# A change to a kernel

A Trainium2 kernel in Tile for eight cores. Each change is traced through the code before it is run; then its result is given, and at the end why.

## The inputs

From the reference program:

~~~python
kernel_name = 'mk_recurrent_d1_jaxref_r4_507147'
~~~

The reference program's inputs, by name, type and shape, before any split over the cores:

~~~text
L0_attn_x: bfloat16 [8, 1024, 256]
L0_attn_input_weights: bfloat16 [256, 256]
L0_attn_xis: bfloat16 [256]
L0_attn_proj_matrix: bfloat16 [256, 256]
L0_ffn_w1_w: bfloat16 [1024, 256]
L0_ffn_w1_s: bfloat16 [1024]
L0_ffn_w2_w: bfloat16 [1024, 256]
L0_ffn_w2_s: bfloat16 [1024]
L0_ffn_h1_w: bfloat16 [1024, 1024]
L0_ffn_h1_s: bfloat16 [1024]
L0_ffn_h2_w: bfloat16 [1024, 1024]
L0_ffn_h2_s: bfloat16 [1024]
L0_ffn_w3_w: bfloat16 [256, 1024]
L0_ffn_w3_s: bfloat16 [256]
~~~

## The kernel

This version passes the check below.

~~~python
import math
import concourse.bass as bass
from concourse import mybir
from concourse.libnrt import logical_to_physical_core_id
from concourse.masks import make_identity
from concourse.replica_groups import get_dma_mask_from_physical
BF = mybir.dt.bfloat16
F32 = mybir.dt.float32
ACT = mybir.ActivationFunctionType
ALU = mybir.AluOpType
ET = mybir.EngineType
CORES = ("core_a", "core_b", "hbm")
CHUNKS = [[0, 1], [2, 3], [4], [5], [6], [7]]
XI = [[0, 1, 2, 3], [4, 6, 5, 7]]
A11, A12, NA22, S1, S2, S3, S4 = range(7)
def input_shard_spec():
    return {
        "L0_attn_x": (CORES, None, None),
        "L0_ffn_h1_w": (("core_a", "core_b"), "hbm"),
        "L0_ffn_h2_w": (("core_a", "core_b"), "hbm"),
        "L0_ffn_h2_s": (("core_a", "core_b"),),
        "L0_ffn_w3_w": (None, CORES),
        "L0_attn_input_weights": (CORES, None),
    }
def kernel(tc, ins, outs):
    nc = tc.nc
    x, out = ins["L0_attn_x"], outs[0]
    w1, w2 = ins["L0_ffn_w1_w"], ins["L0_ffn_w2_w"]
    h1w, h2w, w3 = ins["L0_ffn_h1_w"], ins["L0_ffn_h2_w"], ins["L0_ffn_w3_w"]
    xis = ins["L0_attn_xis"]
    V, G, S, PE = nc.vector, nc.gpsimd, nc.scalar, nc.tensor
    with (
        tc.sbuf_pool(name="const", bufs=1) as cp,
        tc.sbuf_pool(name="work", bufs=2) as wp,
        tc.psum_pool(name="ps", bufs=8) as pp,
    ):
        def ps_f32():
            return pp.tile([128, 512], F32, name="ps", tag="ps")
        def ps_bf():
            return pp.tile([128, 1024], BF, name="psb", tag="ps")
        def flat(ap):
            return ap.rearrange("p a b -> p (a b)")
        ident = cp.tile([128, 128], BF, name="ident")
        x_sb = cp.tile([128, 8, 256], BF, name="x_sb")
        w12_sb = cp.tile([128, 8, 512], BF, name="w12_sb", tag="hB0")
        w12v = w12_sb[:].rearrange("p (a b) n -> p a (b n)", a=4)
        w1_sb, w2_sb = (w12v[:, q, :].rearrange("p (t d) -> p t d", t=4) for q in (0, 1))
        w1T, w2T = (w12v[:, q, :].rearrange("p (k c) -> p k c", k=2) for q in (2, 3))
        wl_sb = cp.tile([128, 2, 128], BF, name="wl_sb")
        pj_sb = cp.tile([128, 512], BF, name="pj_sb")
        iw_sb = cp.tile([32, 256], BF, name="iw_sb")
        h1_sb = cp.tile([128, 1024], BF, name="h1_sb", tag="h1_sb")
        h2_sb = cp.tile([128, 1024], BF, name="h2_sb")
        w3_sb = cp.tile([128, 2, 128], BF, name="w3_sb")
        sca_sb = cp.tile([16, 128], BF, name="sca_sb")
        scb_sb = cp.tile([12, 128], BF, name="scb_sb")
        xis_bc = cp.tile([128, 256], BF, name="xis_bc")
        xv = x[0].rearrange("(p i) d -> p i d", i=8)
        w1v = w1.rearrange("(t p) d -> p t d", p=128)
        w2v = w2.rearrange("(t p) d -> p t d", p=128)
        nc.sync.dma_start(out=x_sb[:, 0:2, :], in_=xv[:, 0:2, :])
        S.dma_start(out=x_sb[:, 2:4, :], in_=xv[:, 2:4, :])
        nc.sync.dma_start(out=w1_sb[:, 0:4, :], in_=w1v[:, 0:4, :])
        S.dma_start(out=w2_sb[:, 0:4, :], in_=w2v[:, 0:4, :])
        S.dma_start(out=x_sb[:, 4:8, :], in_=xv[:, 4:8, :])
        pid = nc.sync.partition_id()
        for q, w in enumerate((w1, w2)):
            nc.sync.dma_start(out=wl_sb[:, q, :], in_=w[bass.ds((pid // 2) * 128 + 512, 128), bass.ds((pid % 2) * 128, 128)])
        nc.sync.dma_start(out=sca_sb[0:8, :], in_=ins["L0_ffn_w1_s"].rearrange("(t p) -> t p", p=128))
        nc.sync.dma_start(out=sca_sb[8:16, :], in_=ins["L0_ffn_w2_s"].rearrange("(t p) -> t p", p=128))
        def load_blocks(dst, src, bs=range(4)):
            sv = src.rearrange("(g c) (k b r) -> b c k g r", c=32, b=4, r=32)
            for b in bs:
                nc.sync.dma_start(
                    out=dst[32 * b : 32 * b + 32, :].rearrange("c (k g r) -> c k g r", r=32, k=sv.shape[2]),
                    in_=sv[b],
                )
        load_blocks(h1_sb, h1w)
        load_blocks(pj_sb, ins["L0_attn_proj_matrix"])
        nc.sync.dma_start(out=iw_sb[:], in_=ins["L0_attn_input_weights"][:, :])
        zero = cp.tile([128, 512], BF, name="zero", tag="zero")
        V.memset(zero[:], 0.0)
        make_identity(nc, ident[:])
        dummy = cp.tile([128, 1], F32, name="dummy")
        eps = cp.tile([128, 1], F32, name="eps")
        V.memset(eps[:], 1e-5)
        nmr = cp.tile([128, 4], F32, name="nmr")
        mhalf = cp.tile([128, 4], F32, name="mhalf")
        V.memset(mhalf[:], -0.5)
        S.activation(dummy[:], zero[:, 0:1], ACT.Sqrt)
        mineW = cp.tile([128, 256], BF, name="mineW")
        evW = cp.tile([128, 8, 256], BF, name="evW", tag="evW")
        pjT = cp.tile([128, 2, 256], BF, name="pjT")
        iwT = cp.tile([128, 2, 32], BF, name="iwT")
        mine = [cp.tile([128, 1792 + 320 * l], BF, name=f"mine{l}") for l in range(2)]
        ev = [cp.tile([128, 8, 1792 + 320 * l], BF, name=f"ev{l}") for l in range(2)]
        recv = [cp.tile([128, 7, 256 * len(c)], BF, name=f"recv{n}") for n, c in enumerate(CHUNKS)]
        sca = cp.tile([128, 16], F32, name="sca")
        scb = cp.tile([128, 12], F32, name="scb")
        bias2 = cp.tile([128, 2], F32, name="bias2")
        xn = cp.tile([128, 8, 512], BF, name="xn", tag="hB1")
        y_sb = [cp.tile([128, 256 * len(c)], BF, name=f"y{n}") for n, c in enumerate(CHUNKS)]
        xnT_all = cp.tile([128, 4, 512], BF, name="xnT", tag="xw")
        xnT = [xnT_all[:, 2 * g : 2 * g + 2, :] for g in range(2)]
        nbc = [cp.tile([128, 512], F32, name=f"nbc{g}", tag=f"nbc{g}") for g in range(2)]
        nhc = cp.tile([128, 2], F32, name="nhc")
        feat = [cp.tile([128, 2, 512], BF, name=f"feat{g}") for g in range(2)]
        s_sb = [cp.tile([128, 4, 256], BF, name=f"s{g}") for g in range(2)]
        hA = [cp.tile([128, 8, 512], BF, name=f"hA{g}", tag=f"hA{g}") for g in range(2)]
        def tr(ps_ap, in_ap):
            n = in_ap.shape[0]
            PE.transpose(ps_ap, in_ap, ident[:n, :n])
        mvs, rss = [], []
        sts = {}
        def ln_bn(t):
            sts[t] = wp.tile([128, 6], F32, name=f"st{t}", bufs=1)
            V.bn_stats(sts[t][:], x_sb[:, t, :])
        def ln_rstd(g, i0=0, i1=4, eng=S):
            if i0 == 0:
                mvs.append(cp.tile([128, 4, 2], F32, name=f"mv{g}"))
                rss.append(cp.tile([128, 4], F32, name=f"rs{g}"))
            for i in range(i0, i1):
                V.bn_aggr(mvs[g][:, i, :], sts[4 * g + i][:])
            if eng is S:
                S.activation(rss[g][:, i0:i1], mvs[g][:, i0:i1, 1], ACT.Sqrt, bias=eps[:])
            else:
                eng.tensor_scalar(rss[g][:, i0:i1], mvs[g][:, i0:i1, 1], 1e-5, None, ALU.add)
                eng.tensor_tensor(rss[g][:, i0:i1], rss[g][:, i0:i1], mhalf[:, i0:i1], ALU.pow)
        def ln_recip(g, i0=0, i1=4):
            V.reciprocal(rss[g][:, i0:i1], rss[g][:, i0:i1])
        def ln_norm(g, i, eng):
            mv, rs = mvs[g], rss[g]
            o, xi = xn[:, 4 * g + i, 0:256], x_sb[:, 4 * g + i, :]
            if eng is S:
                S.activation(o, xi, ACT.Identity, scale=rs[:, i : i + 1], bias=nmr[:, i : i + 1])
            else:
                eng.tensor_scalar(o, xi, mv[:, i, 0:1], rs[:, i : i + 1], ALU.subtract, ALU.mult)
        def xn_transpose(g, eng, i0=0, i1=4):
            n = i1 - i0
            ps = ps_bf()
            for i in range(n):
                for kt in range(2):
                    tr(ps[:, (kt * n + i) * 128 : (kt * n + i + 1) * 128],
                       xn[:, XI[g][i0 + i], kt * 128 : (kt + 1) * 128])
            o = xnT[g][:, :, i0 * 128 : i1 * 128]
            iv = ps[:, 0 : 256 * n].rearrange("p (a b) -> p a b", a=2)
            if eng is S:
                S.copy(o, iv)
            else:
                V.tensor_copy(o, iv)
        def w_transpose(src, dst):
            for h in range(2):
                ps = ps_bf()
                iv = ps[:, 0:512].rearrange("p (a b) -> p a b", a=2)
                for kt in range(2):
                    for i in range(2):
                        tr(iv[:, kt, i * 128 : (i + 1) * 128], src[:, 2 * h + i, kt * 128 : (kt + 1) * 128])
                S.copy(dst[:, :, 256 * h : 256 * h + 256], iv)
        def w_gather():
            ps = ps_bf()
            for q in range(2):
                tr(ps[:, q * 128 : (q + 1) * 128], wl_sb[:, q, :])
            V.tensor_copy(mineW[:], ps[:, 0:256])
            cc.remote_dma_broadcast_einops(evW[:], mineW[:], remote_sem=cc.sems[-1], repeat="R p f -> S p R f")
        raws = {}
        def h_transpose(l, src):
            ps = ps_bf()
            for k in range(4):
                for h in range(2):
                    o = (2 * k + h) * 128
                    tr(ps[:, o : o + 128], src[:, h, k * 128 : (k + 1) * 128])
            raws[l] = cp.tile([128, 1024], BF, name=f"raw{l}", tag="raw")
            V.tensor_copy(raws[l][:], ps[:])
        def h_pieces(l, eng):
            m = mine[l][:, 0:1792].rearrange("p (a b) -> p a b", a=7)
            def blkv(b):
                return m[:, b, :].rearrange("p (k c) -> p k c", k=2)
            rv = raws[l][:].rearrange("p (j c h r) -> p h c j r", j=2, c=2, h=2)
            a11, a12, a21, a22 = rv[:, 0, 0], rv[:, 0, 1], rv[:, 1, 0], rv[:, 1, 1]
            if l:
                eng.tensor_copy(blkv(A11), a11)
                eng.tensor_copy(blkv(A12), a12)
                eng.tensor_scalar(blkv(NA22), a22, -1.0, None, ALU.mult)
            else:
                S.copy(blkv(A11), a11)
                S.copy(blkv(A12), a12)
                S.mul(blkv(NA22), a22, -1.0)
            eng.tensor_tensor(blkv(S1), a21, a22, ALU.add)
            eng.tensor_tensor(blkv(S3), a11, a21, ALU.subtract)
            eng.tensor_tensor(blkv(S2), blkv(S1), a11, ALU.subtract)
            eng.tensor_tensor(blkv(S4), a12, blkv(S2), ALU.subtract)
        def stage1_mm(g, i):
            pab = ps_f32(), ps_f32()
            for q in range(2):
                for kt in range(2):
                    if i < 4:
                        w = (w1T, w2T)[q][:, kt, i * 128 : (i + 1) * 128]
                    else:
                        w = evW[:, 2 * i - 8 + kt, q * 128 : (q + 1) * 128]
                    PE.matmul(pab[q][:], w, xnT[g][:, kt, :], start=kt == 0, stop=kt == 1)
            return pab
        def stage1_half(i, pab, h):
            pab = pab or (ps_f32(), ps_f32())
            o = slice(256 * h, 256 * h + 256)
            for q in range(2):
                for kt in range(2):
                    PE.matmul(pab[q][:, o], (w1T, w2T)[q][:, kt, i * 128 : (i + 1) * 128], xnT[0][:, kt, o],
                              start=h == 0 and kt == 0, stop=kt == 1, skip_group_check=True)
            return pab
        def stage1_post(g, i, pab):
            pa, pb = pab
            sil = wp.tile([128, 512], F32, name="sil", bufs=2)
            S.activation(sil[:], pa[:], ACT.Silu, scale=sca[:, i : i + 1])
            V.scalar_tensor_tensor(hA[g][:, i, :], pb[:], sca[:, 8 + i : 9 + i], sil[:], ALU.mult, ALU.mult)
        def stage1_tile(g, i):
            stage1_post(g, i, stage1_mm(g, i))
        Ts = {}
        def t_tiles(key):
            Ts[key] = [wp.tile([128, 4, 256], BF, name=f"T{n}") for n in range(4)]
        def t_ops(key, src, k0):
            t1, t2, t3, t4 = (t[:, k0 : k0 + 2, :] for t in Ts[key])
            sv = src[:].rearrange("p (k h) n -> p h k n", h=2)[:, :, k0 : k0 + 2, :]
            b11, b12, b21, b22 = sv[:, 0, :, 0:256], sv[:, 0, :, 256:512], sv[:, 1, :, 0:256], sv[:, 1, :, 256:512]
            G.tensor_tensor(t1, b12, b11, ALU.subtract)
            G.tensor_tensor(t2, b22, t1, ALU.subtract)
            G.tensor_tensor(t3, b22, b12, ALU.subtract)
            G.tensor_tensor(t4, t2, b21, ALU.subtract)
        def unit(l, g, src, dst, key, ts, c0, w, fin=False, early=None, keep=None):
            n = len(ts)
            T1, T2, T3, T4 = (t[:, :, c0 : c0 + w] for t in Ts[key])
            sv = src[:].rearrange("p (k h) n -> p h k n", h=2)
            B11, B21 = sv[:, 0, :, c0 : c0 + w], sv[:, 1, :, c0 : c0 + w]
            B22 = sv[:, 1, :, 256 + c0 : 256 + c0 + w]
            P, Q, R, W = ps_f32(), ps_f32(), ps_f32(), ps_f32()
            e = ev[l][:, :, 0:1792].rearrange("p r (b k c) -> p r b k c", b=7, k=2)
            def mm(bank, blk, rhs, first, tis=None):
                for ti, t in enumerate(ts if tis is None else tis):
                    for kt in range(4):
                        PE.matmul(bank[:, ti * w : (ti + 1) * w], e[:, 2 * t + kt // 2, blk, kt % 2, :],
                                  rhs[:, kt, :], start=first and ti == 0 and kt == 0, stop=True,
                                  skip_group_check=True)
            def act(half, c, ap, tis=None):
                if l:
                    a, b = (0, n) if tis is None else (tis[0], tis[-1] + 1)
                    o = dst[:].rearrange("p (k h) n -> p h k n", h=2)[:, half, ts[a] : ts[b - 1] + 1, c + c0 : c + c0 + w]
                    S.activation(o, ap[:, a * w : b * w].rearrange("p (k n) -> p k n", k=b - a), ACT.Gelu)
                    return
                for ti, t in enumerate(ts):
                    if tis is None or ti in tis:
                        j = 2 * t + half
                        S.activation(dst[:, j, c + c0 : c + c0 + w], ap[:, ti * w : (ti + 1) * w], ACT.Gelu,
                                     scale=scb[:, j : j + 1])
            m1 = wp.tile([128, 512], F32, name="m1", bufs=1)
            u2 = wp.tile([128, 512], F32, name="u2")
            u3 = keep or wp.tile([128, 512], F32, name="u3", bufs=1)
            c22 = wp.tile([128, 512], F32, name="c22", bufs=1)
            mm(P, A11, B11, True)
            if fin:
                S.copy(m1[:], P[:])
            else:
                V.tensor_copy(m1[:], P[:])
            mm(Q, S2, T2, True)
            V.tensor_tensor(u2[:], Q[:], m1[:], ALU.add)
            if early:
                early()
            if fin:
                yield
            mm(P, A12, B21, False)
            act(0, 0, P)
            yield
            mm(Q, S3, T3, False)
            V.tensor_tensor(u3[:], Q[:], m1[:], ALU.add)
            yield
            parts = [(0, 2), (2, 3), (3, 4)] if fin else [(0, n)]
            def q22():
                mm(R, S1, T1, True)
                V.tensor_tensor(c22[:], R[:], u3[:], ALU.add)
                act(1, 256, c22)
                if fin:
                    V.tensor_tensor(u2[:], R[:], u2[:], ALU.add)
            def q21():
                mm(W, NA22, T4, True)
                c = wp.tile([128, 512], F32, name="m1", bufs=1) if fin else u3
                V.tensor_tensor(c[:], W[:], u3[:], ALU.add)
                act(1, 0, c)
            (q21 if fin else q22)()
            yield
            if fin:
                q22()
            elif not keep:
                q21()
            yield
            for a, b in parts:
                r = ps_f32() if fin else R
                mm(r, S4, B22, fin, ts[a:b])
                for h in range(1 if fin else 2):
                    k = b - a if fin else (b - a) // 2
                    o = a + h * k
                    V.tensor_tensor(u2[:, o * w : (o + k) * w], r[:, h * k * w : (h + 1) * k * w],
                                    u2[:, o * w : (o + k) * w], ALU.add)
                    act(0, 256, u2, range(o, o + k))
                if fin:
                    yield
        def quarter_left():
            sl = cp.tile([128, 4, 2, 2, 128], BF, name="sl", tag="evW")
            a11, a12, a21, a22 = quarter_blocks()
            V.tensor_tensor(sl[:, 0], a21, a22, ALU.add)
            V.tensor_tensor(sl[:, 1], sl[:, 0], a11, ALU.subtract)
            V.tensor_tensor(sl[:, 2], a11, a21, ALU.subtract)
            V.tensor_tensor(sl[:, 3], a12, sl[:, 1], ALU.subtract)
            return sl
        def quarter_blocks():
            e = ev[0][:, :, NA22 * 256 : NA22 * 256 + 256].rearrange(
                "p (i t j) (k c) -> p i j t k c", i=2, t=2, k=2)
            return e[:, 0, 0], e[:, 0, 1], e[:, 1, 0], e[:, 1, 1]
        def quarter_right(key, eng):
            tl = cp.tile([128, 4, 2, 128], BF, name="tl", tag="h1_sb")
            b11, b12, b21, b22 = quarter_tokens(key)
            eng.tensor_tensor(tl[:, 0], b12, b11, ALU.subtract)
            eng.tensor_tensor(tl[:, 1], b22, tl[:, 0], ALU.subtract)
            eng.tensor_tensor(tl[:, 2], b22, b12, ALU.subtract)
            eng.tensor_tensor(tl[:, 3], tl[:, 1], b21, ALU.subtract)
            return tl
        def quarter_tokens(key):
            t4 = Ts[key][3]
            return [t4[:, 2 * k : 2 * k + 2, 128 * j : 128 * j + 128] for k in range(2) for j in range(2)]
        def quarters(dst, key, sl, tl, us, fill):
            a11, a12, a21, a22 = quarter_blocks()
            b11, b12, b21, b22 = quarter_tokens(key)
            ta = cp.tile([128, 512], F32, name="qa", tag="nbc1")
            tb = wp.tile([128, 512], F32, name="c22", bufs=1)
            m1, u2, u3 = ta[:, 0:256], ta[:, 256:512], tb[:, 0:256]
            def mm(bank, lhs, rhs, first):
                for t in range(2):
                    for k in range(2):
                        PE.matmul(bank[:, t * 128 : (t + 1) * 128], lhs[:, t, k, :], rhs[:, k, :],
                                  start=first and t == 0 and k == 0, stop=True, skip_group_check=True)
            def v(ap):
                return ap.rearrange("p (t n) -> p t n", t=2)
            def uq(i, j):
                return v(us[i][:])[:, :, 128 * j : 128 * j + 128]
            def act(i, j):
                for t in range(2):
                    o = 4 * i + 2 * t + 1
                    S.activation(dst[:, o, 128 * j : 128 * j + 128], uq(i, j)[:, t, :], ACT.Gelu, scale=scb[:, o : o + 1])
            X, Y, Z, W = ps_f32(), ps_f32(), ps_f32(), ps_f32()
            mm(X, a11, b11, True)
            S.copy(m1, X[:, 0:256])
            mm(Y, sl[:, 1], tl[:, 1], True)
            V.tensor_tensor(u2, Y[:, 0:256], m1, ALU.add)
            mm(Z, sl[:, 0], tl[:, 0], True)
            mm(W, a22, tl[:, 3], True)
            fill()
            mm(X, a12, b21, False)
            V.tensor_tensor(uq(0, 0), v(X[:, 0:256]), uq(0, 0), ALU.add)
            act(0, 0)
            mm(Y, sl[:, 2], tl[:, 2], False)
            V.tensor_tensor(u3, Y[:, 0:256], m1, ALU.add)
            V.tensor_tensor(uq(1, 1), v(u3), uq(1, 1), ALU.add)
            V.tensor_tensor(uq(1, 1), v(Z[:, 0:256]), uq(1, 1), ALU.add)
            act(1, 1)
            def rest():
                mm(Z, sl[:, 3], b22, False)
                V.tensor_tensor(uq(1, 0), v(u3), uq(1, 0), ALU.add)
                V.tensor_tensor(uq(1, 0), uq(1, 0), v(W[:, 0:256]), ALU.subtract)
                act(1, 0)
                V.tensor_tensor(uq(0, 1), v(u2), uq(0, 1), ALU.add)
                V.tensor_tensor(uq(0, 1), v(Z[:, 0:256]), uq(0, 1), ALU.add)
                act(0, 1)
            return rest
        def run_keep(*a, early, keep):
            u = unit(*a, early=early, keep=keep)
            for _ in range(4):
                next(u)
            return lambda: next(u, None)
        def run(*a, mid=(), early=None):
            for n, _ in enumerate(unit(*a, early=early)):
                if n < len(mid):
                    mid[n]()
        def norms(g):
            nn = cp.tile([128, 4], F32, name=f"nn{g}")
            nd = tc.dram_tile([4, 128], F32, name=f"nd{g}")
            o, i0, i1 = nn[:], mvs[g][:, :, 1], rss[g][:]
            if g:
                o = o.rearrange("p (a b) -> p a b", a=2)
                i0, i1 = (i.rearrange("p (b a) -> p a b", a=2) for i in (i0, i1))
            G.tensor_tensor(o, i0, i1, ALU.mult)
            G.tensor_tensor(o, o, i1, ALU.mult)
            nc.sync.dma_start(out=nd[:].rearrange("i p -> p i"), in_=nn[:])
            return nd
        def feats(g):
            for r in range(2):
                ps = ps_f32()
                for kt in range(2):
                    PE.matmul(ps[:], pjT[:, kt, r * 128 : (r + 1) * 128], xnT[g][:, kt, :],
                              start=kt == 0, stop=kt == 1)
                V.scalar_tensor_tensor(ps[:], nbc[g][:], nhc[:, r : r + 1], ps[:], ALU.mult, ALU.add)
                S.activation(feat[g][:, r, :], ps[:], ACT.Exp, scale=scb[:, 8 + r : 9 + r])
        def attn(g):
            for t2 in range(2):
                ps = ps_f32()
                for t in range(2):
                    for r in range(2):
                        PE.matmul(ps[:, t * 256 : (t + 1) * 256],
                                  feat[g][:, r, (2 * t2 + t) * 128 : (2 * t2 + t + 1) * 128],
                                  ev[1][:, :, 2048 + 32 * r : 2080 + 32 * r], start=r == 0, stop=r == 1)
                V.tensor_copy(flat(s_sb[g][:, 2 * t2 : 2 * t2 + 2, :]), ps[:])
        EVEN, ODD = (0, 2, 4, 6), (1, 3, 5, 7)
        def last_mm(t, hsrc, ks, ps=None, d0=0, d1=256):
            first = ps is None
            if first:
                ps = ps_f32()
            for n, kt in enumerate(ks):
                PE.matmul(ps[:, d0:d1], hsrc[:, kt, t * 128 : (t + 1) * 128],
                          ev[1][:, kt, 1792 + d0 : 1792 + d1],
                          start=first and n == 0, stop=not first and n == len(ks) - 1, skip_group_check=True)
            return ps
        def last_th(ps, d0=0, d1=256):
            th = wp.tile([128, d1 - d0], F32, name=f"th{d1 - d0}")
            S.activation(th[:], ps[:, d0:d1], ACT.Tanh, scale=0.5)
            return th
        def last_qq(g, t, ps, th, d0=0, d1=256):
            qq = wp.tile([128, d1 - d0], F32, name=f"qq{d1 - d0}")
            V.tensor_tensor(qq[:], ps[:, d0:d1], s_sb[g][:, t, d0:d1], ALU.mult)
            return th, qq, d0, d1
        def last_a(g, t, ps, d0=0, d1=256):
            return last_qq(g, t, ps, last_th(ps, d0, d1), d0, d1)
        def last_b(g, t, tq):
            th, qq, d0, d1 = tq
            sg = wp.tile([128, d1 - d0], BF, name=f"sg{d1 - d0}")
            V.scalar_tensor_tensor(sg[:], th[:], 1.0, qq[:], ALU.add, ALU.mult)
            return sg, d0, d1
        def last_c(g, t, sgd):
            sg, d0, d1 = sgd
            tt = XI[g][t]
            n = next(n for n, c in enumerate(CHUNKS) if tt in c)
            o = CHUNKS[n].index(tt) * 256
            V.tensor_tensor(y_sb[n][:, o + d0 : o + d1], sg[:], x_sb[:, tt, d0:d1], ALU.add)
        def last2_a(g, tiles, hsrc):
            pss = [last_mm(t, hsrc, ODD, last_mm(t, hsrc, EVEN)) for t in tiles]
            return [last_a(g, t, ps) for t, ps in zip(tiles, pss)]
        def last2_b(g, tiles, tqs):
            sgs = [last_b(g, t, tq) for t, tq in zip(tiles, tqs)]
            for t, sg in zip(tiles, sgs):
                last_c(g, t, sg)
        def left_ops(key, src, k0, eng):
            s1, s2, s3, s4 = (t[:, k0 : k0 + 2, :] for t in Ts[key])
            sv = src[:].rearrange("p (k h) (i n) -> p i h k n", h=2, i=2)[:, :, :, k0 : k0 + 2, :]
            a11, a12, a21, a22 = sv[:, 0, 0], sv[:, 0, 1], sv[:, 1, 0], sv[:, 1, 1]
            eng.tensor_tensor(s1, a21, a22, ALU.add)
            eng.tensor_tensor(s2, s1, a11, ALU.subtract)
            G.tensor_tensor(s3, a11, a21, ALU.subtract)
            G.tensor_tensor(s4, a12, s2, ALU.subtract)
        def w3_quarters():
            wv = ev[1][:, :, 1792:2048].rearrange("p (k h) (c n) -> p h c k n", h=2, c=2)
            return wv[:, 0, 0], wv[:, 0, 1], wv[:, 1, 0], wv[:, 1, 1]
        def w3_ops():
            tw = cp.tile([128, 4, 4, 128], BF, name="tw", tag="xw")
            b11, b12, b21, b22 = w3_quarters()
            G.tensor_tensor(tw[:, 0], b12, b11, ALU.subtract)
            G.tensor_tensor(tw[:, 1], b22, tw[:, 0], ALU.subtract)
            G.tensor_tensor(tw[:, 2], b22, b12, ALU.subtract)
            G.tensor_tensor(tw[:, 3], tw[:, 1], b21, ALU.subtract)
            return tw
        def last_unit(key, src, tw):
            S1, S2, S3, S4 = (t[:] for t in Ts[key])
            sv = src[:].rearrange("p (k h) (i n) -> p i h k n", h=2, i=2)
            b11, b12, b21, b22 = w3_quarters()
            def mm(bank, lhs, rhs, first):
                for t in range(2):
                    for kt in range(4):
                        PE.matmul(bank[:, t * 128 : (t + 1) * 128], lhs[:, kt, t * 128 : (t + 1) * 128], rhs[:, kt, :],
                                  start=first and t == 0 and kt == 0, stop=True, skip_group_check=True)
            def post(i, k, c):
                def v(ap):
                    return ap.rearrange("p (t n) -> p t n", t=2)
                th = wp.tile([128, 256], F32, name="th256")
                S.activation(th[:], c, ACT.Tanh, scale=0.5)
                qq = wp.tile([128, 256], F32, name="qq256")
                sg = wp.tile([128, 256], BF, name="sg256")
                tt, dd = slice(2 * i, 2 * i + 2), slice(128 * k, 128 * k + 128)
                V.tensor_tensor(v(qq[:]), v(c), s_sb[0][:, tt, dd], ALU.mult)
                def rest():
                    V.scalar_tensor_tensor(sg[:], th[:], 1.0, qq[:], ALU.add, ALU.mult)
                    V.tensor_tensor(v(y_sb[i][:])[:, :, dd], v(sg[:]), x_sb[:, tt, dd], ALU.add)
                return rest
            P = ps_f32()
            tmp = [wp.tile([128, 512], F32, name="sil", bufs=2) for _ in range(2)]
            m1, u2, u3, c22 = (t[:, o : o + 256] for t in tmp for o in (0, 256))
            mm(P, sv[:, 0, 0], b11, True)
            S.copy(m1, P[:, 0:256])
            yield
            mm(P, sv[:, 0, 1], b21, False)
            rest = post(0, 0, P[:, 0:256])
            Q = ps_f32()
            mm(Q, S2, tw[:, 1], True)
            V.tensor_tensor(u2, Q[:, 0:256], m1, ALU.add)
            yield
            rest()
            mm(Q, S3, tw[:, 2], False)
            V.tensor_tensor(u3, Q[:, 0:256], m1, ALU.add)
            yield
            R = ps_f32()
            mm(R, S1, tw[:, 0], True)
            V.tensor_tensor(c22, R[:, 0:256], u3, ALU.add)
            rest = post(1, 1, c22)
            W = ps_f32()
            mm(W, sv[:, 1, 1], tw[:, 3], True)
            V.tensor_tensor(m1, u3, W[:, 0:256], ALU.subtract)
            rest()
            rest = post(1, 0, m1)
            yield
            mm(R, S4, b22, False)
            V.tensor_tensor(u2, R[:, 0:256], u2, ALU.add)
            rest()
            rest = post(0, 1, u2)
            yield
            rest()
        with tc.collective(
            replica_groups=[list(range(8))],
            shared_outs=[evW[:]] + [e[:] for e in ev] + [r[:] for r in recv],
            sems=3 + len(CHUNKS),
        ) as cc:
            def gather(l):
                cc.remote_dma_broadcast_einops(
                    ev[l][:], mine[l][:], remote_sem=cc.sems[l],
                    repeat="R p f -> S p R f",
                )
            def gather_wait(l):
                cc.wait_inc(cc.sems[l], 16, acquire=[ev[l][:]])
            def send(cs):
                for arm in tc.SwitchCoreId([ET.Pool]):
                    r = arm.logical % 8
                    dst = logical_to_physical_core_id(arm.logical - r, arm.node_id_4)
                    inc = 0
                    for q in range(1, 8):
                        src = logical_to_physical_core_id(arm.logical - r + q, arm.node_id_4)
                        inc += get_dma_mask_from_physical(src, dst).bit_count()
                    for c in cs:
                        if r:
                            cc.remote_dma(
                                recv[c][:, r - 1, :], y_sb[c][:], remote_sem=cc.sems[2 + c],
                                pid=dst % 8, routing_id=arm.pa.rid,
                                dma_engine_mask=get_dma_mask_from_physical(int(arm) % 128, dst),
                            )
                        else:
                            cc.wait_inc(cc.sems[2 + c], inc, acquire=[recv[c][:]])
            def store(cs):
                for own in (True, False):
                    for c in cs:
                        n = len(CHUNKS[c])
                        t0 = CHUNKS[c][0]
                        ov = out.rearrange("r (p i) d -> p r i d", i=8)[:, :, t0 : t0 + n, :]
                        if own:
                            nc.sync.dma_start(out=ov[:, 0], in_=y_sb[c][:].rearrange("p (i d) -> p i d", i=n),
                                              cond=pid == 0)
                        else:
                            nc.sync.dma_start(out=ov[:, 1:8],
                                              in_=recv[c][:].rearrange("p r (i d) -> p r i d", i=n),
                                              cond=pid == 0)
            with tc.manual_schedule(engines={ET.PE, ET.Activation, ET.DVE, ET.Pool}):
                ps = ps_f32()
                for i in range(7):
                    PE.matmul(ps[:], zero[:, 0:128], zero[:], start=True, stop=True)
                G.dma_start(out=scb_sb[0:8, :], in_=ins["L0_ffn_h1_s"].rearrange("(t p) -> t p", p=128))
                G.dma_start(out=scb_sb[8:10, :], in_=xis.rearrange("(t p) -> t p", p=128))
                G.dma_start(out=scb_sb[10:12, :], in_=ins["L0_ffn_w3_s"].rearrange("(t p) -> t p", p=128))
                G.dma_start(out=w3_sb[:], in_=w3.rearrange("(t p) k -> p t k", p=128))
                G.dma_start(out=xis_bc[:], in_=xis.rearrange("(o d) -> o d", o=1).to_broadcast([128, 256]))
                ln_bn(0)
                ln_bn(1)
                ln_rstd(0, 0, 2)
                ln_bn(2)
                ln_bn(3)
                ln_rstd(0, 2, 4)
                ln_recip(0, 0, 2)
                ln_norm(0, 0, V)
                ln_norm(0, 1, V)
                ln_recip(0, 2, 4)
                ln_norm(0, 2, V)
                ln_norm(0, 3, V)
                w_transpose(w1_sb, w1T)
                xn_transpose(0, V, 0, 2)
                w_transpose(w2_sb, w2T)
                w_gather()
                xn_transpose(0, V, 2, 4)
                pst = ps_bf()
                S.activation(dummy[:], zero[:, 0:1], ACT.Silu)
                m0 = stage1_half(0, None, 0)
                m1 = stage1_half(1, None, 0)
                tr(pst[:, :16], sca_sb[:])
                for t in range(4, 8):
                    ln_bn(t)
                    if t == 5:
                        V.tensor_copy(sca[:], pst[:, :16])
                nds = [norms(0)]
                ln_rstd(1, eng=G)
                G.tensor_tensor(nmr[:], mvs[1][:, :, 0], rss[1][:], ALU.mult)
                G.tensor_scalar(nmr[:], nmr[:], -1.0, None, ALU.mult)
                nds.append(norms(1))
                hs_bc = cp.tile([128, 512], BF, name="hs_bc", tag="zero")[:, 0:256]
                load_blocks(h2_sb, h2w, range(3))
                nc.sync.dma_start(out=hs_bc, in_=ins["L0_ffn_h2_s"].rearrange("(o d) -> o d", o=1).to_broadcast([128, 256]))
                for g in range(2):
                    nc.sync.dma_start(
                        out=nbc[g][:], in_=nds[g][:].rearrange("(o i) p -> o (i p)", o=1).to_broadcast([128, 512])
                    )
                load_blocks(h2_sb, h2w, range(3, 4))
                stage1_half(0, m0, 1)
                stage1_half(1, m1, 1)
                m2 = stage1_mm(0, 2)
                stage1_post(0, 0, m0)
                raws[0] = cp.tile([128, 1024], BF, name="raw0", tag="raw")
                V.transpose(raws[0][:], h1_sb[:])
                stage1_post(0, 1, m1)
                stage1_post(0, 2, m2)
                for i in range(2):
                    ln_norm(1, i, V)
                for i in range(2, 4):
                    ln_norm(1, i, S)
                stage1_tile(0, 3)
                h_pieces(0, G)
                gather(0)
                iwsq = cp.tile([128, 2, 32], BF, name="iwsq")
                cc.wait_inc(cc.sems[-1], 16, acquire=[evW[:]])
                stage1_tile(0, 4)
                pst = ps_bf()
                tr(pst[:, :12], scb_sb[:])
                for kt in range(2):
                    tr(pst[:, 64 + kt * 32 : 96 + kt * 32], iw_sb[:, kt * 128 : (kt + 1) * 128])
                V.tensor_copy(scb[:], pst[:, :12])
                V.tensor_copy(flat(iwT[:]), pst[:, 64:128])
                V.tensor_scalar(bias2[:], scb[:, 8:10], 2.0, -math.log(512.0), ALU.mult, ALU.add)
                V.tensor_scalar(nhc[:], scb[:, 8:10], -128.0, None, ALU.mult)
                m5 = stage1_mm(0, 5)
                xn_transpose(1, S)
                stage1_post(0, 5, m5)
                stage1_tile(0, 6)
                stage1_tile(0, 7)
                t_tiles("A0")
                for i in range(8):
                    stage1_tile(1, i)
                    if i == 0:
                        t_ops("A0", hA[0], 0)
                        t_ops("A0", hA[0], 2)
                    if i == 0:
                        V.transpose(flat(pjT[:]), pj_sb[:])
                        V.scalar_tensor_tensor(iwsq[:], iwT[:], -0.5, iwT[:], ALU.mult, ALU.mult)
                        V.tensor_tensor(iwsq[:, 0, :], iwsq[:, 0, :], iwsq[:, 1, :], ALU.add)
                for t in range(2):
                    G.tensor_scalar(w3_sb[:, t, :], w3_sb[:, t, :], scb[:, 10 + t : 11 + t], None, ALU.mult)
                t_tiles("A1")
                t_ops("A1", hA[1], 0)
                t_ops("A1", hA[1], 2)
                gather_wait(0)
                hB = [cp.tile([128, 8, 512], BF, name=f"hB{g}", tag=f"hB{g}") for g in range(2)]
                ps = ps_f32()
                for r in range(2):
                    o = ps[:, r * 32 : (r + 1) * 32]
                    for kt in range(2):
                        PE.matmul(o, pjT[:, kt, r * 128 : (r + 1) * 128], iwT[:, kt, :], start=kt == 0, stop=False)
                    PE.matmul(o, xis_bc[:, r * 128 : (r + 1) * 128], iwsq[:, 0, :], start=False, stop=True)
                for r in range(2):
                    S.activation(mine[1][:, 2048 + 32 * r : 2080 + 32 * r], ps[:, r * 32 : (r + 1) * 32], ACT.Exp,
                                 scale=scb[:, 8 + r : 9 + r], bias=bias2[:, r : r + 1])
                feats(0)
                U0, U1, ALL = (0, 1), (2, 3), (0, 1, 2, 3)
                def early():
                    feats(1)
                    ps = ps_bf()
                    for t in range(2):
                        tr(ps[:, t * 128 : (t + 1) * 128], w3_sb[:, t, :])
                    V.tensor_copy(mine[1][:, 1792:2048], ps[:, 0:256])
                ua = cp.tile([128, 512], F32, name="ua", tag="nbc0")
                c12 = run_keep(0, 0, hA[0], hB[0], "A0", U0, 0, 256, early=early, keep=ua)
                sl = quarter_left()
                tl = quarter_right("A0", V)
                def early(c12=c12):
                    c12()
                    raws[1] = cp.tile([128, 1024], BF, name="raw1", tag="raw")
                    V.transpose(raws[1][:], h2_sb[:])
                    rv = raws[1][:].rearrange("p (k o) -> p k o", k=4)
                    sv = hs_bc.rearrange("p (k o) -> p k o", k=1).to_broadcast([128, 4, 256])
                    V.tensor_tensor(rv, rv, sv, ALU.mult)
                ub = wp.tile([128, 512], F32, name="u3", bufs=1)
                c12 = run_keep(0, 0, hA[0], hB[0], "A0", U1, 0, 256, early=early, keep=ub)
                h_pieces(1, G)
                gather(1)
                rest = quarters(hB[0], "A0", sl, tl, (ua, ub), c12)
                ua = cp.tile([128, 512], F32, name="ua", tag="nbc0")
                c12 = run_keep(0, 1, hA[1], hB[1], "A1", U0, 0, 256, early=rest, keep=ua)
                tl = quarter_right("A1", V)
                t_tiles("B0")
                t_ops("B0", hB[0], 0)
                t_ops("B0", hB[0], 2)
                ub = wp.tile([128, 512], F32, name="u3", bufs=1)
                c12 = run_keep(0, 1, hA[1], hB[1], "A1", U1, 0, 256, early=c12, keep=ub)
                rest = quarters(hB[1], "A1", sl, tl, (ua, ub), c12)
                gather_wait(1)
                hC = [cp.tile([128, 8, 512], BF, name=f"hC{g}", tag=f"hA{g}") for g in range(2)]
                run(1, 0, hB[0], hC[0], "B0", U0, 0, 256, early=rest, mid=[lambda: None, lambda: None, lambda: attn(0)])
                t_tiles("B1")
                t_ops("B1", hB[1], 0)
                t_ops("B1", hB[1], 2)
                tw = w3_ops()
                t_tiles("S0")
                left_ops("S0", hC[0], 0, G)
                run(1, 0, hB[0], hC[0], "B0", U1, 0, 256, mid=[lambda: None, lambda: None, lambda: attn(1)])
                ua = unit(1, 1, hB[1], hC[1], "B1", ALL, 0, 128)
                ub = unit(1, 1, hB[1], hC[1], "B1", ALL, 128, 128, True)
                lu = last_unit("S0", hC[0], tw)
                next(ua)
                left_ops("S0", hC[0], 2, V)
                next(lu)
                next(ua)
                next(lu)
                next(ua)
                next(lu)
                next(ua)
                next(lu)
                next(ua, None)
                next(lu)
                next(ub)
                next(lu, None)
                last2_b(1, (0,), last2_a(1, (0,), hC[1]))
                next(ub)
                (t5,) = last2_a(1, (2,), hC[1])
                next(ub)
                s5 = last_b(1, 2, t5)
                next(ub)
                last_c(1, 2, s5)
                next(ub)
                p1 = last_mm(1, hC[1], EVEN)
                th1 = last_th(last_mm(1, hC[1], ODD, p1))
                next(ub)
                next(ub)
                next(ub)
                q1 = last_qq(1, 1, p1, th1)
                p3 = last_mm(3, hC[1], ODD, None, 0, 128)
                p4 = last_mm(3, hC[1], ODD, None, 128, 256)
                s1 = last_b(1, 1, q1)
                last_c(1, 1, s1)
                q3 = last_a(1, 3, last_mm(3, hC[1], EVEN, p3, 0, 128), 0, 128)
                q4 = last_a(1, 3, last_mm(3, hC[1], EVEN, p4, 128, 256), 128, 256)
                s3 = last_b(1, 3, q3)
                s4 = last_b(1, 3, q4)
                last_c(1, 3, s3)
                last_c(1, 3, s4)
            for cs in ([1], [0], [2, 3], [4, 5]):
                send(cs)
                for c in [cs] if cs[0] > 3 else [[c] for c in cs]:
                    store(c)
~~~

## The check

Each version is built for the chip and then run in the instruction-level simulator with its race detector on. The run must end, and the outputs must be finite and agree with the reference within bounds. A version can fail by a data race, a semaphore race, a deadlock, NaN or inf, wrong values, a read of memory that it has not written, or a refusal by the build. The simulator fills memory that was never written with NaN and refuses most reads of bytes that still belong to an earlier tile. Tile gives a tile its slot at its first write; tiles of one tag take their slots in the order in which the code first writes them, while other ready work may be reordered; a deadlock over slots is found when the kernel is built.

## Change 1, to the kernel above

~~~diff
--- before.py
+++ after.py
@@ -50,7 +50,7 @@
         pj_sb = cp.tile([128, 512], BF, name="pj_sb")
         iw_sb = cp.tile([32, 256], BF, name="iw_sb")
         h1_sb = cp.tile([128, 1024], BF, name="h1_sb", tag="h1_sb")
-        h2_sb = cp.tile([128, 1024], BF, name="h2_sb")
+        h2_sb = cp.tile([128, 1024], BF, name="h2_sb", tag="h2_sb")
         w3_sb = cp.tile([128, 2, 128], BF, name="w3_sb")
         sca_sb = cp.tile([16, 128], BF, name="sca_sb")
         scb_sb = cp.tile([12, 128], BF, name="scb_sb")
@@ -301,13 +301,13 @@
                     act(0, 256, u2, range(o, o + k))
                 if fin:
                     yield
-        def quarter_left():
+        def quarter_left(eng):
             sl = cp.tile([128, 4, 2, 2, 128], BF, name="sl", tag="evW")
             a11, a12, a21, a22 = quarter_blocks()
-            V.tensor_tensor(sl[:, 0], a21, a22, ALU.add)
-            V.tensor_tensor(sl[:, 1], sl[:, 0], a11, ALU.subtract)
-            V.tensor_tensor(sl[:, 2], a11, a21, ALU.subtract)
-            V.tensor_tensor(sl[:, 3], a12, sl[:, 1], ALU.subtract)
+            eng.tensor_tensor(sl[:, 0], a21, a22, ALU.add)
+            eng.tensor_tensor(sl[:, 1], sl[:, 0], a11, ALU.subtract)
+            eng.tensor_tensor(sl[:, 2], a11, a21, ALU.subtract)
+            eng.tensor_tensor(sl[:, 3], a12, sl[:, 1], ALU.subtract)
             return sl
         def quarter_blocks():
             e = ev[0][:, :, NA22 * 256 : NA22 * 256 + 256].rearrange(
@@ -351,15 +351,16 @@
             mm(Z, sl[:, 0], tl[:, 0], True)
             mm(W, a22, tl[:, 3], True)
             fill()
-            mm(X, a12, b21, False)
-            V.tensor_tensor(uq(0, 0), v(X[:, 0:256]), uq(0, 0), ALU.add)
-            act(0, 0)
-            mm(Y, sl[:, 2], tl[:, 2], False)
-            V.tensor_tensor(u3, Y[:, 0:256], m1, ALU.add)
-            V.tensor_tensor(uq(1, 1), v(u3), uq(1, 1), ALU.add)
-            V.tensor_tensor(uq(1, 1), v(Z[:, 0:256]), uq(1, 1), ALU.add)
-            act(1, 1)
-            def rest():
+            def second():
+                mm(X, a12, b21, False)
+                V.tensor_tensor(uq(0, 0), v(X[:, 0:256]), uq(0, 0), ALU.add)
+                act(0, 0)
+                mm(Y, sl[:, 2], tl[:, 2], False)
+                V.tensor_tensor(u3, Y[:, 0:256], m1, ALU.add)
+                V.tensor_tensor(uq(1, 1), v(u3), uq(1, 1), ALU.add)
+                V.tensor_tensor(uq(1, 1), v(Z[:, 0:256]), uq(1, 1), ALU.add)
+                act(1, 1)
+            def third():
                 mm(Z, sl[:, 3], b22, False)
                 V.tensor_tensor(uq(1, 0), v(u3), uq(1, 0), ALU.add)
                 V.tensor_tensor(uq(1, 0), uq(1, 0), v(W[:, 0:256]), ALU.subtract)
@@ -367,11 +368,13 @@
                 V.tensor_tensor(uq(0, 1), v(u2), uq(0, 1), ALU.add)
                 V.tensor_tensor(uq(0, 1), v(Z[:, 0:256]), uq(0, 1), ALU.add)
                 act(0, 1)
-            return rest
-        def run_keep(*a, early, keep):
+            return second, third
+        def run_keep(*a, early, keep, mid=None):
             u = unit(*a, early=early, keep=keep)
-            for _ in range(4):
+            for n in range(4):
                 next(u)
+                if n == 1 and mid:
+                    mid()
             return lambda: next(u, None)
         def run(*a, mid=(), early=None):
             for n, _ in enumerate(unit(*a, early=early)):
@@ -673,7 +676,7 @@
                     V.tensor_copy(mine[1][:, 1792:2048], ps[:, 0:256])
                 ua = cp.tile([128, 512], F32, name="ua", tag="nbc0")
                 c12 = run_keep(0, 0, hA[0], hB[0], "A0", U0, 0, 256, early=early, keep=ua)
-                sl = quarter_left()
+                sl = quarter_left(G)
                 tl = quarter_right("A0", V)
                 def early(c12=c12):
                     c12()
@@ -686,19 +689,19 @@
                 c12 = run_keep(0, 0, hA[0], hB[0], "A0", U1, 0, 256, early=early, keep=ub)
                 h_pieces(1, G)
                 gather(1)
-                rest = quarters(hB[0], "A0", sl, tl, (ua, ub), c12)
-                ua = cp.tile([128, 512], F32, name="ua", tag="nbc0")
-                c12 = run_keep(0, 1, hA[1], hB[1], "A1", U0, 0, 256, early=rest, keep=ua)
+                second, third = quarters(hB[0], "A0", sl, tl, (ua, ub), c12)
+                ua = cp.tile([128, 512], F32, name="ua", tag="h2_sb")
+                c12 = run_keep(0, 1, hA[1], hB[1], "A1", U0, 0, 256, early=second, mid=third, keep=ua)
                 tl = quarter_right("A1", V)
                 t_tiles("B0")
                 t_ops("B0", hB[0], 0)
                 t_ops("B0", hB[0], 2)
-                ub = wp.tile([128, 512], F32, name="u3", bufs=1)
+                ub = cp.tile([128, 512], F32, name="ub", tag="nbc0")
                 c12 = run_keep(0, 1, hA[1], hB[1], "A1", U1, 0, 256, early=c12, keep=ub)
-                rest = quarters(hB[1], "A1", sl, tl, (ua, ub), c12)
+                second, third = quarters(hB[1], "A1", sl, tl, (ua, ub), c12)
                 gather_wait(1)
                 hC = [cp.tile([128, 8, 512], BF, name=f"hC{g}", tag=f"hA{g}") for g in range(2)]
-                run(1, 0, hB[0], hC[0], "B0", U0, 0, 256, early=rest, mid=[lambda: None, lambda: None, lambda: attn(0)])
+                run(1, 0, hB[0], hC[0], "B0", U0, 0, 256, early=second, mid=[lambda: None, third, lambda: attn(0)])
                 t_tiles("B1")
                 t_ops("B1", hB[1], 0)
                 t_ops("B1", hB[1], 2)
~~~

### Trace

1. The hunks, in order.
   - `h2_sb` gets the explicit tag `"h2_sb"` in the bufs=1 pool `cp` ([128,1024] BF, 2048 bytes per partition).
   - `quarter_left(eng)` lets the caller choose the engine for four ops that write `sl` (tag `evW`) from `ev[0]`.
   - `quarters` defers what followed `fill()` into `second()`, and the old `rest` becomes `third()`. This touches banks X, Y, Z, W, `ta` (tag `nbc1`), `tb` (tag `c22`), and `us`.
   - `run_keep` gains `mid`, called after the yield numbered n == 1.
   - The call site passes `G` to `quarter_left`.
   - At the later call sites the second `ua` moves from `nbc0` to `h2_sb`, and the second `ub` from `u3` in `wp` to `nbc0`. `second` goes in as `early`, `third` as `mid` or as entry 1 of `run`'s list.

2. Tag `h2_sb`: does the new `ua` fit, and is the old tile dead? F32 512 is 2048 bytes, equal to BF 1024, so there is no growth. `h2_sb` is written by `load_blocks` and read only by `V.transpose(raws[1][:], h2_sb[:])`, inside the `early` of the A0/U1 unit. The new `ua` is first written by `V.tensor_tensor(u3[:], Q[:], m1[:], ALU.add)` with `u3 = keep`, in the A1/U0 unit. That is later on the same engine, in code order, and the slot release orders it. Closed by the transpose line.

3. `quarter_left(G)`: are the operands legal on Pool? `sl` and `ev[0]` are both SBUF, BF, on 128 partitions. The Trainium skill's GPSIMD reference bars PSUM, and none is named here. The shapes are [128,2,2,128] on both sides: `e` splits r into i, t, j, leaving t, k, c as free dims, three beyond the partition. `sl[:, 0]` is contiguous with the same dims, so all operands agree.

   Pool reads `sl[:, 0]` in the second op after writing it in the first. The same reference warns that consecutive Pool instructions are no barrier between Q7 cores. Each core here reads only the partitions it wrote, and Tile tracks the dependency besides.

   Who wrote `ev[0]`? `gather_wait(0)` acquires `ev[0][:]` earlier. The slot's earlier tile, `evW`, is last read by `stage1_mm` for i >= 4, and all its incoming writes were awaited by `cc.wait_inc(cc.sems[-1], 16, acquire=[evW[:]])`.

4. Can the Pool order now block? Before `sl`, Pool has `t_ops("A1", hA[1], 2)`; after it, `h_pieces(1, G)` and `gather(1)`. The `sl` ops wait on stage 1 reads and gather 0, both earlier. `h_pieces(1, G)` waits on `raws[1]` from Vector, whose predecessors (`c12`, the A0/U1 unit, `tl`) need no `sl`. PE first needs `sl[:, 1]` in `quarters`, after the two A0 `run_keep` calls. No cycle.

5. Where do `second` and `third` fall inside the A1/U0 unit? With l=0, fin=False the order is: P with A11, copy to `m1`, Q with S2, `u2`, then `early()` = `second`. Then P with A12, act, yield n=0. Next Q with S3, write `u3` (= new `ua`), yield n=1, then `third`. Next `q22` writes R and `c22`, yield n=2. With `keep`, `q21` is skipped, yield n=3. Four `next` calls stop there.

6. Is anything that `third` reads overwritten before it?
   - `u3` of `quarters` is `tb`, tag `c22`, bufs=1. `tb` is first written in `second`. The unit's own `c22` is called earlier but first written in `q22`, after n=1. Since a slot goes to a tile at first write, the order is A0/U1's `c22`, `tb`, A1/U0's `c22`. All reads of `tb` are in `second` and `third`, before `q22`.
   - `u2` of `quarters` lies in `ta`, tag `nbc1`; the next `ta` is written by the following `quarters` call.
   - `us[0]` is the first `ua` in `nbc0`. Between `second` and `third` the unit writes the new `ua`. Had that stayed in `nbc0`, its first write would wait for a read placed behind it on Vector. It is now in `h2_sb`, so that cycle does not arise.
   - `us[1]` is the first `ub`, tag `u3`. Both A1 units pass `keep`, so neither allocates a new `u3`.

7. The second round. `ub` in `nbc0` is first written in A1/U1 at its `u3` line. The earlier `ua` there is last read by `act(0, 1)` in `third`, called inside A1/U0, before. `quarters(hB[1], ...)` then takes (`ua` in `h2_sb`, `ub` in `nbc0`). In `run(1, 0, ..., U0)`, `early=second`; at n=1 the list gives `third`; at n=2 `attn(0)`. This unit has no keep, so it takes a fresh `u3`, written before n=1 and thus before `third`. The `us[1]` tile no longer occupies that tag. The `u3` tile's predecessor is the first `ub`, dead since A1/U0's `third`. `c22` is again written at n=2, behind `third`.

8. PSUM, 8 banks of tag `ps`. Entering `quarters`, the kept unit holds R only (its W is never written). X, Y, Z, W make 5. `fill()` finishes R, leaving 4. The next unit's P and Q make 6 when `second` runs; X and Y then finish. `third` finishes Z and W before the unit's R is written. At n=2 of `run`, `attn(0)` adds banks beside R, with four or fewer held. Never 8 held by tiles whose last reader lies behind a first write on PE.

   Accumulation: `mm(X, a12, b21, False)` and the like come after P and Q started other groups. The PSUM page says a starting matmul clears bits over its own bank; live tiles hold different banks, so X, Y, Z keep theirs. Z is read for uq(1,1) in `second`, before `mm(Z, sl[:, 3], b22, False)` in `third`, as the sum requires.

9. The inputs of the deferred matmuls. `second` reads `b21` and `tl[:, 2]`; `third` reads `b22` from T4 of the key. For A0, `t_ops("B0", ...)` takes A0's T slots (bufs=2) and comes after `run_keep` returns, hence after `third`; `quarter_right("A1", V)` rewrites tag `h1_sb` after it too. For A1, `t_tiles("B1")` follows `run(1, 0, ...)`, which contains `third`. `sl` has no later tenant.

10. Outputs of `third`: rows 1, 3, 5, 7 of `hB`. `t_ops("B0", hB[0], 0)` follows `third`, as does every layer 1 unit on `hB[0]`. `hB[1]` is first read by `t_ops("B1", ...)`, after `run`. `hC[0]` reuses `hA0`, whose last readers, the A0 units' `c12`, are past.

11. Python names: `second` and `third` close over locals of `quarters`. The tuple `us` is bound at the call, so rebinding `ua` and `ub` leaves it alone. `mid` is keyword-only and defaults to None, so the A0 calls are unaffected.

12. Weighing: no fault was found on the printed lines. The riskiest access is `third` reading `tb` and the kept tiles while the next unit is under way; it should hold because `q22` first writes `c22` after yield n=1, and because the keeps sit in `h2_sb` and `nbc0`. The forecast is a pass, with some doubt left for the tight slot order.

Verdict before the run: it passes the check (chance of passing: 90 in 100).

### Result

The version passed the check.

## Why change 1 passed

A near version deadlocked:

~~~text
concourse.bass_interp.DeadlockException: Deadlock detected!
Tile ua_737 (needed by I-797, InstTensorTensor from kernel.py::272) is waiting for a slot of tag 'nbc0' of pool 'const' (bufs=1); all of that tag's slots are held by ua_542.
If the tiles on a line above must be live at the same time, raise bufs= for their tag or give some of them another tag.
Core 0, ins I-802, InstTensorTensor from kernel.py::365 deadlocked waiting for instruction I-797, InstTensorTensor from kernel.py::272 to start in instruction I-802
Core 0, ins I-803, InstTensorTensor from kernel.py::366 deadlocked waiting for instruction I-802, InstTensorTensor from kernel.py::365 to complete in instruction I-803
[cut]
~~~

From that version to this one:

~~~diff
--- before.py
+++ after.py
@@ -51,5 +51,5 @@
         iw_sb = cp.tile([32, 256], BF, name="iw_sb")
         h1_sb = cp.tile([128, 1024], BF, name="h1_sb", tag="h1_sb")
-        h2_sb = cp.tile([128, 1024], BF, name="h2_sb")
+        h2_sb = cp.tile([128, 1024], BF, name="h2_sb", tag="h2_sb")
         w3_sb = cp.tile([128, 2, 128], BF, name="w3_sb")
         sca_sb = cp.tile([16, 128], BF, name="sca_sb")
@@ -691,5 +691,5 @@
                 gather(1)
                 second, third = quarters(hB[0], "A0", sl, tl, (ua, ub), c12)
-                ua = cp.tile([128, 512], F32, name="ua", tag="nbc0")
+                ua = cp.tile([128, 512], F32, name="ua", tag="h2_sb")
                 c12 = run_keep(0, 1, hA[1], hB[1], "A1", U0, 0, 256, early=second, mid=third, keep=ua)
                 tl = quarter_right("A1", V)
@@ -697,5 +697,5 @@
                 t_ops("B0", hB[0], 0)
                 t_ops("B0", hB[0], 2)
-                ub = wp.tile([128, 512], F32, name="u3", bufs=1)
+                ub = cp.tile([128, 512], F32, name="ub", tag="nbc0")
                 c12 = run_keep(0, 1, hA[1], hB[1], "A1", U1, 0, 256, early=c12, keep=ub)
                 second, third = quarters(hB[1], "A1", sl, tl, (ua, ub), c12)
~~~

The danger is a kept tile claimed for the next unit while `third` still has to read the old one.

With `keep`, A1/U0 first writes `ua` at `V.tensor_tensor(u3[:], Q[:], m1[:], ALU.add)`, before the yield at n == 1. `third` runs after that yield, and its `uq(0, 1)` operations still use the A0 `ua`, `us[0]`.

In the near version both tiles had tag `nbc0` in a bufs=1 pool. The message says `ua_737`, needed by I-797, waits for the slot held by `ua_542`; I-802 and I-803, at lines 365 and 366, are the first two Vector operations of `third` (an add and a subtract on `uq(1, 0)`), queued behind I-797. The write waits for reads placed behind it on its own engine. That rule comes from the message and the code. The build found the cycle, so no program reached a chip.

`ua = cp.tile([128, 512], F32, name="ua", tag="h2_sb")` breaks it: `h2_sb` is dead after `V.transpose(raws[1][:], h2_sb[:])`, and both tiles take 2048 bytes per partition.

The `ub` line meets the same rule in the second round, in the layer 1 unit that `run` starts. `run` takes a fresh `u3` before its `third` reads `us[1]`; a `ub` left in tag `u3` would likely block it (not run). Its `nbc0` slot is free because the first `ua` ends in A1/U0's `third`.

The trace in hindsight. Step 6 decided it: it says that had `ua` "stayed in `nbc0`, its first write would wait for a read placed behind it on Vector", which is the cycle in the near version's message. Step 7 closes the matching risk for `ub` and tag `u3`. Recounting agrees: four `next` calls stop at n=3, `c22` is written after n=1, PSUM goes 5, 4, 6 banks, and `third`'s acts write rows 1, 3, 5, 7. The pass settles the doubt about slot order left in step 12. Moving `sl` to Pool, closed in steps 3 and 4, built and ran without a cycle in the simulator.

To carry over. When work that reads a kept tile is deferred into the next unit, check whether that unit first writes a tile of the same single-slot tag ahead of the deferred reads on the same engine, and check it again for each later unit.
